# A change to a kernel

A Trainium2 kernel in raw Bass. Each change is traced through the code before it is run; then its result is given, and at the end why.

## The inputs

From the reference program:

~~~python
kernel_name = 'mk_gnn_ffn_d1_gnn_r8_61dbb5'
~~~

The reference program's inputs, by name, type and shape:

~~~text
x: float32 [1250, 512]
src: int32 [41250]
dst: int32 [41250]
L0_gnn_W1: float32 [128, 512]
L0_gnn_b1: float32 [128]
L0_gnn_W2: float32 [64, 128]
L0_gnn_b2: float32 [64]
L0_gnn_Wd1: float32 [128, 64]
L0_gnn_bd1: float32 [128]
L0_gnn_Wd2: float32 [256, 128]
L0_gnn_bd2: float32 [256]
L0_gnn_Wd3: float32 [512, 256]
L0_gnn_bd3: float32 [512]
L0_ffn_expert_weights: float32 [512, 2]
L0_ffn_expert_indices: int32 [512, 2]
L0_ffn_w1: float32 [8, 512, 256]
L0_ffn_w2: float32 [8, 256, 512]
~~~

## The kernel

This version passes the check below. Parts that the changes do not touch are left out, as marked.

~~~python
from contextlib import ExitStack
import concourse.bass as bass
from concourse import mybir
ALU = mybir.AluOpType
ACT = mybir.ActivationFunctionType
AX = mybir.AxisListType
F32 = mybir.dt.float32
BF16 = mybir.dt.bfloat16
FP16 = mybir.dt.float16
F32R = mybir.dt.float32r
I32 = mybir.dt.int32
P = 128
# ... lines 13 to 15 left out
def gnn_moe(nc, x, src, dst, W1T, b1, W2T, b2, Wd1T, bd1, Wd2T, bd2, Wd3T, bd3, gate_w, gate_i,
# ... lines 17 to 24 left out
    CH = ceil_div(N, P)
    TAIL = N - (CH - 1) * P
    NP = CH * P
    TC = T // P
# ... lines 29 to 42 left out
    NPW = NP + 24
# ... lines 44 to 49 left out
    NWIN = ceil_div(NP, SLOW)
# ... lines 51 to 56 left out
    assert CH * WIDE_LAST <= 512 and T % P == 0 and ROWS <= P and N + WIDE_LAST <= NPW and NWIN * SLOW == NP and STEP * CH <= 256
# ... lines 58 to 66 left out
    FINAL = [NBATCH - 1 - (NP - WIDE_LAST - P * (c + 1)) // ADVANCE for c in range(CH - 1)]
    COUNTED = [b + BUILD_BANKS - 1 for b in FINAL[0:EARLY]]
    assert FULL_BATCHES % BUILD_BANKS == 0 and JUDGED < PROJECTED[2] < COUNTED[0] and COUNTED[-1] < FULL_BATCHES
    SPANS = [(a, min(512, NP - a)) for a in range(0, NP, 512)]
    CHUNKS = [(a // P, (a + n) // P) for a, n in SPANS]
    assert len(SPANS) == 3 and SPANS[0][1] == T
    ctx = ExitStack()
    with ctx:
# ... lines 75 to 83 left out
        bank = [ctx.enter_context(nc.psum_tensor(f"bank{i}", [P, 512], F32)) for i in range(8)]
# ... lines 85 to 101 left out
        at2, at2_r = sb2("at2", [P, CH, NP], BF16, "at2_r")
        at_flat = at[:, :, :].rearrange("p c n -> p (c n)").bitcast(F32)
        at2_flat = at2[:, :, :].rearrange("p c n -> p (c n)").bitcast(F32)
# ... lines 105 to 107 left out
        hi_row = at2_flat[0:ROWS, 2 * rowlen:3 * rowlen].bitcast(I32)
        lo_row = at2_flat[0:ROWS, 3 * rowlen:3 * rowlen + rowlen // 2].bitcast(BF16)
        key_row = at2_flat[0:ROWS, 3 * rowlen + rowlen // 2:4 * rowlen].bitcast(BF16)
        carry_row = at2_flat[0:ROWS, 4 * rowlen:4 * rowlen + P // 2].bitcast(BF16)
        falls = at2_flat[0:ROWS, 5 * rowlen:6 * rowlen]
        frow = at2_flat[0:ROWS, 6 * rowlen:8 * rowlen].rearrange("p (k e) -> p k e", k=2)
        y1t = at2_flat[:, 0:NP]
        y2t = at2_flat[:, NP:3 * NP].rearrange("p (k n) -> p k n", k=2)
        W_HI = 3
        w1_len, w2_len = KD * FF, KF * D
        w_hi = at_r[:, 0:W_HI * (w1_len + w2_len)].rearrange("p (b n) -> p b n", b=W_HI)
        w_hi_more = at2_r[:, 4 * D:4 * D + w1_len + w2_len]
        hidden = at2_r[:, 0:4 * KF * T].rearrange("p (b h k t) -> p b h k t", b=2, h=2, k=KF)
        w1_lo = ew1_r[:, :].rearrange("p (e k n) -> p e k n", e=NE, k=KD)
        w2_lo = ew2_r[:, :].rearrange("p (e k n) -> p e k n", e=NE, k=KF)
        RING_LEN = max(RING * BATCH * (P + COLS), 5 * NP + J * SLOTS)
        ring, ring_r = sb2("ring", [P, RING_LEN], BF16, "ring_r")
        n_src = RING * BATCH * P
        hot_src = ring[:, 0:n_src].rearrange("p (r t n) -> p r t n", r=RING, t=BATCH)
        hot_dst = ring[:, n_src:n_src + RING * BATCH * COLS].rearrange("p (r t n) -> p r t n", r=RING, t=BATCH)
        part = ring[:, 0:3 * NP].rearrange("p (k c n) -> p k c n", k=3, c=CH)
        rest = ring[:, 3 * NP:5 * NP].bitcast(F32).rearrange("p (c n) -> p c n", c=CH)
        part2 = ring[:, 0:NP].rearrange("p (c n) -> p c n", c=CH)
        part3 = ring[:, NP:2 * NP].rearrange("p (c n) -> p c n", c=CH)
        rest2 = rest[:, :, 0:LAT]
        H_RAW = 3
        ring_flat = ring[:, :].bitcast(F32)
        xn2t_lo = ring_r[:, 0:KD * T].rearrange("p (k t) -> p k t", k=KD)
        h_raw = ring_flat[:, KD * T:KD * T + H_RAW * T].rearrange("p (b t) -> p b t", b=H_RAW)
        TP = NBATCH * BATCH
        lo2 = sb("lo2", [P, TP, 2], FP16)
        key2 = sb("key2", [P, TP, 2], FP16)
        hot_carry = sb("hot_carry", [P, FULL_BATCHES, CH], BF16)
        next_first = sb("next_first", [ROWS, 1], I32)
        first_f = sb("first_f", [ROWS, ROWG + 1])
        last_f = sb("last_f", [ROWS, ROWG + 1])
        firsts = sb("firsts", [1, NBATCH * BG])
        column_i = sb("column_i", [1, NBATCH], I32)
        lowest = sb("lowest", [1, NBATCH])
        shift = sb("shift", [1, NBATCH * BG])
        PACKED_BITS = 6
        PACKED = 1 << PACKED_BITS
        WORDS = 1
        kept_shift = sb("kept_shift", [1, NBATCH * BG])
        high_pair = sb("high_pair", [1, NBATCH])
        carry2 = sb("carry2", [P, FULL_BATCHES, 2], FP16)
        shift_i = sb("shift_i", [1, NBATCH * WORDS], I32)
        NV = 3 * ROWG + 2
        viol = sb("viol", [ROWS, NV])
        NZ = FULL_BATCHES + 3
        first_viol = sb("first_viol", [1, NZ + NV])
        n_viol = sb("n_viol", [1, 1])
        slow_i = sb("slow_i", [1, 1], I32)
        base_t = sb("base_t", [P, 1])
        xnt, xnt_r = sb2("xnt", [P, KD, NP], F32, "xnt_r")
        xnt_flat = xnt[:, :, :].rearrange("p k n -> p (k n)")
        h1t = xnt_flat[:, 0:NP]
        zt = xnt_flat[:, NP:2 * NP]
        xg_t = xnt_r[:, 2 * NP:2 * NP + 4 * KD * SLOTS].rearrange("p (b k h t) -> p b k h t", b=2, h=2, k=KD)
        xn2t = xnt_r[:, 2 * NP:2 * NP + KD * T].rearrange("p (k t) -> p k t", k=KD)
        dinv_row = xnt_flat[:, 2 * NP:3 * NP]
        xn = sb("xn", [P, 2, D])
        SWEPT = 4
        sweep = xn[:, :, :].rearrange("p a n -> p (a n)").bitcast(BF16).rearrange("p (i n) -> p i n", i=SWEPT)
        XG = 3
        xg = ring_flat[:, 0:XG * 2 * D].rearrange("p (b h n) -> p b h n", b=XG, h=2)
        hs_raw = ring_flat[:, XG * 2 * D:XG * 2 * D + KF * SLOTS].rearrange("p (k t) -> p k t", k=KF)
        hs_part = ring_flat[:, XG * 2 * D + KF * SLOTS:XG * 2 * D + 2 * KF * SLOTS].rearrange("p (k t) -> p k t", k=KF)
        hs = at2_r[:, 4 * NP:4 * NP + 4 * KF * SLOTS].rearrange("p (b h k t) -> p b h k t", b=2, h=2, k=KF)
        x2_more = at2_flat[:, 3 * NP:3 * NP + 2 * D].rearrange("p (b n) -> p b n", b=2)
        KEPT = 3
        y_out = [at2_flat[:, o:o + 2 * D].rearrange("p (h n) -> p h n", h=2) for o in (0, 2 * D, 8 * D)]
        rank_hot = ring[:, 5 * NP:5 * NP + J * SLOTS].rearrange("p (j n) -> p j n", j=J)
        skey = xn[:, :, :].rearrange("p a n -> p (a n)")[:, 0:3 * TP].rearrange("p (k t) -> p k t", k=3)
        hi_win = ring_flat[:, BATCH * P // 2:BATCH * P // 2 + TP]
        iota_slots = sb("iota_slots", [P, SLOTS], FP16)
        iota_dst = sb("iota_dst", [P, COLS], FP16)
        iota_chunk = sb("iota_chunk", [P, CH], FP16)
        before = sb("before", [P, P], BF16)
        VALUES = 5
        value = sb("value", [P, J, VALUES], BF16)
        chosen_value = sb("chosen_value", [P, J, VALUES, NE], BF16)
        repeats = sb("repeats", [P, TC])
# ... lines 191 to 281 left out
        s_hsb = sem("s_hsb")
# ... lines 283 to 303 left out
        s_p1 = sem("s_p1")
        s_p2 = sem("s_p2")
        s_agg1 = sem("s_agg1")
        s_agg1s = sem("s_agg1s")
# ... lines 308 to 312 left out
        s_q1 = sem("s_q1")
        s_q2 = sem("s_q2")
        s_q2_pad = sem("s_q2_pad")
        s_agg2 = sem("s_agg2")
# ... lines 317 to 382 left out
        def by_tile(of, a, b):
            return of[:, a * ROWT:b * ROWT].rearrange("p (r t) k -> p t r k", t=ROWT)
        def by_row(of, a, b):
            return of[:, 0:TILES].rearrange("p (t r) -> p t r", t=ROWT)[:, :, a:b].unsqueeze(3).to_broadcast(
# ... lines 387 to 406 left out
        def own_blocks(of, width):
            step = width + P
            flat = of[:, :, :].rearrange("p c n -> p (c n)")
# ... lines 410 to 419 left out
        def _(sp):
# ... lines 421 to 457 left out
            with sp.If(dense != 0):
# ... lines 459 to 465 left out
            with sp.If(sparse != 0):
                for i, rows in enumerate((xn, x2_more)):
# ... lines 468 to 476 left out
        def _(pool):
# ... lines 478 to 489 left out
            nc.gpsimd.iota(lowest[:, :], pattern=[[ADVANCE, NBATCH]], base=NP - WIDE_LAST - ADVANCE * (NBATCH - 1),
# ... lines 491 to 514 left out
            pool.wait_ge(s_shift, 1)
            nc.gpsimd.tensor_scalar(first_viol[:, 0:FULL_BATCHES], shift[:, BG - 1:FULL_BATCHES * BG:BG],
                                    float(WIDE - WINDOW), None, ALU.is_gt).then_inc(s_first_viol, 1)
            nc.gpsimd.tensor_scalar(first_viol[:, FULL_BATCHES:FULL_BATCHES + 1], shift[:, GROUPS - 1:GROUPS],
                                    float(WIDE - WINDOW), None, ALU.is_gt).then_inc(s_first_viol, 1)
            nc.gpsimd.tensor_scalar(first_viol[:, FULL_BATCHES + 1:FULL_BATCHES + 2], firsts[:, 0:1],
                                    0.0, None, ALU.is_gt).then_inc(s_first_viol, 1)
            nc.gpsimd.tensor_scalar(first_viol[:, FULL_BATCHES + 2:FULL_BATCHES + 3],
                                    firsts[:, FULL_BATCHES * BG:FULL_BATCHES * BG + 1],
                                    float(NP - WIDE_LAST), None, ALU.is_lt).then_inc(s_first_viol, 1)
            nc.gpsimd.iota(expert_no[:, :], pattern=[[1, NE]], base=0, channel_multiplier=0,
                           allow_small_or_imprecise_dtypes=True).then_inc(s_const, 1)
            nc.gpsimd.iota(value[:, :, 0], pattern=[[0, J]], base=1, channel_multiplier=1,
                           allow_small_or_imprecise_dtypes=True).then_inc(s_const, 1)
            nc.gpsimd.iota(value[:, :, 1].rearrange("p (c k) -> p c k", k=TOPK), pattern=[[P, TC], [0, TOPK]], base=0,
                           channel_multiplier=0, allow_small_or_imprecise_dtypes=True).then_inc(s_const, 1)
            nc.gpsimd.iota(slot_no[:, :, :].rearrange("p i (a b) -> p i a b", b=2), pattern=[[P, 2], [0, NE // 2], [SLOTS, 2]],
                           base=0, channel_multiplier=1, allow_small_or_imprecise_dtypes=True).then_inc(s_const, 1)
            nc.gpsimd.memset(slot[:, 1], 0.0).then_inc(s_const, 1)
            nc.gpsimd.memset(chosen2[:, J], 0.0).then_inc(s_const, 1)
            nc.gpsimd.affine_select(out=before[:, :], in_=ones_bf[:, :], compare_op=ALU.is_gt, fill=0.0, base=0,
                                    pattern=[[1, P]], channel_multiplier=-1).then_inc(s_const, 1)
            nc.gpsimd.memset(b2_sb[:, :], 0.0).then_inc(s_const, 1)
            pool.wait_ge(s_agg1, len(SPANS))
            nc.gpsimd.memset(part3[:, :, LAT:], 0.0).then_inc(s_q2_pad, 1)
            dense, sparse = is_path(pool, 0), is_path(pool, 1)
            pool.wait_ge(s_ew, 16 * 2 * NE)
            pool.wait_ge(s_agg2, len(SPANS))
            for e in range(2):
                for w, hi in zip(weights(e), weights_hi(e)):
                    nc.gpsimd.tensor_copy(hi, w).then_inc(s_whi, 1)
            with pool.If(sparse != 0):
                def gather(e):
                    if e >= XG:
                        pool.wait_ge(s_xgT, 2 * (e - XG + 1))
                    nc.gpsimd.indirect_dma_start(xg[:, e % XG, 0], None, x2_rows,
                                                 bass.IndirectOffsetOnAxis(from_i[:, 0, e:e + 1].bitcast(mybir.dt.uint32), 0)
                                                 ).then_inc(s_gathered[e % XG], 16)
                    nc.gpsimd.indirect_dma_start(xg[0:MORE, e % XG, 1], None, x2_rows,
                                                 bass.IndirectOffsetOnAxis(from_i[0:MORE, 1, e:e + 1].bitcast(mybir.dt.uint32), 0)
                                                 ).then_inc(s_gathered[e % XG], 16)
                def add_to_tokens(e):
                    for i, n, ready, earlier in ((0, P, s_y, e - 2), (1, MORE, s_y_more, e - 1)):
                        if earlier >= 0:
                            pool.wait_ge(s_added[earlier % 2], 32 * (earlier // 2 + 1))
                        pool.wait_ge(ready, e + 1)
                        nc.gpsimd.indirect_dma_start(out,
                                                     bass.IndirectOffsetOnAxis(to_i[0:n, i, e:e + 1].bitcast(mybir.dt.uint32), 0),
                                                     y_out[e % KEPT][0:n, i], None, compute_op=ALU.add
# ... lines 564 to 574 left out
            with pool.If(dense != 0):
# ... lines 576 to 581 left out
        def _(dve):
# ... lines 583 to 600 left out
            v.scalar_tensor_tensor(lo_row, hi_row, -float(P // STEP), i_src, ALU.mult, ALU.add).then_inc(s_lo_row, 1)
            dve.wait_ge(s_first_f, 1)
            for g in range(ROWG):
                v.scalar_tensor_tensor(key_row[:, g * glen:(g + 1) * glen], i_dst[:, g * glen:(g + 1) * glen], first_f[:, g:g + 1],
                                       hi_row[:, g * glen:(g + 1) * glen], ALU.subtract, ALU.add).then_inc(s_key_row, 1)
            def keep_keys(a, b):
                return v.tensor_copy(by_tile(key2, a, b), by_row(bank[3], a, b))
            def one_hots(slot, lo, key, tiles=BATCH):
                for hot, of, n, lanes in ((hot_src, lo, P, iota_slots), (hot_dst, key, COLS, iota_dst)):
                    last = v.tensor_tensor(hot[:, slot, 0:tiles].rearrange("p t (n a) -> p t n a", a=2),
                                           lanes[:, 0:n].rearrange("p (n a) -> p n a", a=2).unsqueeze(1)
                                           .to_broadcast([P, tiles, n // 2, 2]),
                                           of.unsqueeze(2).to_broadcast([P, tiles, n // 2, 2]),
# ... lines 614 to 617 left out
            v.scalar_tensor_tensor(carry_row, i_dst[:, rowlen - P:], first_f[:, ROWG:], hi_row[:, rowlen - P:],
                                   ALU.subtract, ALU.add).then_inc(s_carry_row, 1)
# ... lines 620 to 630 left out
            link(v.scalar_tensor_tensor(high_pair[:, :], kept[3], float(PACKED), kept[2], ALU.mult, ALU.add))
            v.scalar_tensor_tensor(shift_i[:, :], high_pair[:, :], float(PACKED), kept[1], ALU.mult, ALU.add).then_inc(s_first, 1)
# ... lines 633 to 637 left out
            for b in range(NBATCH):
# ... lines 639 to 661 left out
                if b == CENTRED:
                    dve.wait_ge(s_colsum, 1)
                    v.scalar_tensor_tensor(w1c[:, :, 0:HID], bank[7][:, 0:HID].unsqueeze(1).to_broadcast([P, KD, HID]),
                                           -1.0 / D, w1t_sb[:, :, :], ALU.mult, ALU.add).then_inc(s_w1c, 1)
            slow = is_slow(dve)
            with dve.If(slow != 0):
# ... lines 668 to 672 left out
                v.memset(skey[:, 0, TILES:TP], -float(2 * NP)).then_inc(s_gen_begin, 1)
                v.memset(hi_win[:, TILES:TP], 0.0).then_inc(s_gen_begin, 1)
                dve.wait_ge(s_gen_rowT, 1)
                for to, of in ((skey[:, 0], bank[0]), (hi_win, bank[1])):
                    v.tensor_copy(to[:, 0:TILES].rearrange("p (r t) -> p t r", t=ROWT),
                                  of[:, 0:TILES].rearrange("p (t r) -> p t r", t=ROWT)).then_inc(s_gen_begin, 1)
                dve.wait_ge(s_gen_begin, 5)
                steps = 7
                with dve.Fori(0, NWIN) as w:
# ... lines 682 to 689 left out
                    again(v.scalar_tensor_tensor(skey[:, 1], skey[:, 1], 1.0, hi_win, ALU.add, ALU.add))
                    again(v.tensor_tensor(skey[:, 1], skey[:, 1], skey[:, 2], ALU.mult))
                    again(v.tensor_scalar(key2[:, :, :], skey[:, 1].unsqueeze(2).to_broadcast([P, TP, 2]), -1.0, None, ALU.add))
                    v.tensor_scalar(base_t[:, :], base_t[:, :], float(SLOW), None, ALU.add).then_inc(s_gen_dve, 1)
                    with dve.Fori(0, NBATCH) as b:
                        dve.wait_ge(s_gen_dve, w * steps + steps)
                        dve.wait_ge(s_gen_used, w * NBATCH + b + 1)
                        one_hots(0, lo2[:, bass.ds(b * BATCH, BATCH)], key2[:, bass.ds(b * BATCH, BATCH)]).then_inc(s_gen_ready, 1)
                    dve.wait_ge(s_gen_at, w + 1)
                    v.tensor_tensor(at2[:, :, bass.ds(w * SLOW, SLOW)],
                                    bank[0][:, 0:COLS].rearrange("p (c n) -> p c n", c=CH)[:, :, 0:SLOW],
                                    at[:, :, bass.ds(w * SLOW, SLOW)], ALU.subtract).then_inc(s_gen_at2, 1)
                dve.wait_ge(s_gen_at2, NWIN)
                dve.wait_ge(s_deg, 1)
                kept = ring[:, 0:NP].rearrange("p (c n) -> p c n", c=CH)
                swaps = list(zip(own_blocks(at, NPW), own_blocks(at2, NP), (kept[:, 0:CH - 1], kept[:, CH - 1:])))
# ... lines 706 to 715 left out
            def add_own(blocks):
                n = blocks.shape[1]
                return v.tensor_tensor(blocks, blocks, ident_bf[:, :].unsqueeze(1).to_broadcast([P, n, P]), ALU.add)
            dve.wait_ge(s_hsb, CH)
# ... lines 720 to 723 left out
            def degree_roots(a, b, of):
                link(v.tensor_scalar(deg_std[:, 0, a:b], of[:, a:b], 1.0, None, ALU.add))
                v.scalar_tensor_tensor(deg_std[:, 1, a:b], var[:, a:b], EPS, deg_std[:, 0, a:b], ALU.add,
# ... lines 727 to 740 left out
            for i, (a, b) in enumerate(HALVES):
                for c in range(a, b):
                    dve.wait_ge(s_p0, c + 1)
                    last = v.scalar_tensor_tensor(rest[:, c], h_sb[:, c, 0:HID], norm_col[:, c:c + 1], part[:, 0, c],
                                                  ALU.mult, ALU.subtract)
                last.then_inc(s_r0, 1)
            for i, (a, b) in enumerate(HALVES):
                dve.wait_ge(s_p1, i + 1)
                v.tensor_tensor(part[:, 2, a:b], rest[:, a:b], part[:, 1, a:b], ALU.subtract).then_inc(s_p2, 1)
# ... lines 750 to 754 left out
            for k in range(TOPK):
                last = v.scalar_tensor_tensor(late[:, :, k], gif[:, :, 1 - k], 1.0, gif[:, :, k], ALU.add, ALU.is_equal)
# ... lines 757 to 765 left out
            v.tensor_tensor(weight[:, :, 0], weight[:, :, 0], gw_sb[:, :, 0], ALU.add)
# ... lines 767 to 787 left out
            v.tensor_tensor(loads[:, 0], loads[:, 0], loads[:, 1], ALU.add)
            route(v.tensor_reduce(rank2[:, :, :], ranks[:, :, :, :], AX.X, ALU.add))
            v.tensor_reduce(load[:, 1:2], loads[:, 0], AX.X, ALU.max)
            route(v.scalar_tensor_tensor(rank[:, :], late_j, float(SLOTS - 1), rank2[:, :, 0], ALU.mult, ALU.add))
# ... lines 792 to 799 left out
            def scale_sum1(i):
                a, n = SPANS[i]
                dve.wait_ge(s_dinv_row, i + 1)
                dve.wait_ge(s_agg1, i + 1)
                v.tensor_tensor(h1t[:, a:a + n], bank[4 + i][:, 0:n], dinv_row[:, a:a + n], ALU.mult).then_inc(s_agg1s, 1)
            def scale_h2(i):
                a, b = CHUNKS[i]
                dve.wait_ge(s_h2, i + 1)
                v.tensor_tensor(g2[:, a:b], bank[H2_BANK[i]][:, 0:(b - a) * LAT].rearrange("p (c n) -> p c n", n=LAT),
                                dinv_col[:, a:b].unsqueeze(2).to_broadcast([P, b - a, LAT]), ALU.mult).then_inc(s_g2, 1)
            def rest_h2(i):
                a, b = CHUNKS[i]
                dve.wait_ge(s_g2, i + 1)
                dve.wait_ge(s_q0, i + 1)
                v.tensor_tensor(rest2[:, a:b], g2[:, a:b], part2[:, a:b, 0:LAT], ALU.subtract).then_inc(s_q0r, 1)
            def third_h2(i):
                a, b = CHUNKS[i]
                dve.wait_ge(s_q0r, i + 1)
                dve.wait_ge(s_q1, i + 1)
                v.tensor_tensor(part3[:, a:b, 0:LAT], rest2[:, a:b], part2[:, a:b, LAT:2 * LAT], ALU.subtract).then_inc(s_q2, 1)
            def add_bias(a, b):
# ... lines 821 to 838 stand in the diff
            v.tensor_copy(slot[0:MORE, 1].rearrange("p v e -> p (v e)"),
                          bank[0][0:MORE, VALUES * NE:2 * VALUES * NE]).then_inc(s_slots, 1)
            dve.wait_ge(s_slots, 2)
            v.tensor_tensor(slot_weight[:, :, :], slot[:, :, 2], slot[:, :, 3], ALU.add).then_inc(s_slots, 1)
            v.tensor_scalar(slot_free[:, :, :], slot[:, :, 0], 0.0, None, ALU.is_equal).then_inc(s_slots, 1)
            v.tensor_tensor(slot_token[:, :, :], slot[:, :, 0], slot[:, :, 1], ALU.add).then_inc(s_slots, 1)
            dve.wait_ge(s_slots, 5)
            v.tensor_tensor(slot_weight[:, :, :], slot_weight[:, :, :], slot[:, :, 4], ALU.add).then_inc(s_slot_weight, 1)
            v.scalar_tensor_tensor(slot_token[:, :, :], slot_free[:, :, :], float(T + 1), slot_token[:, :, :],
                                   ALU.mult, ALU.add).then_inc(s_slots, 1)
            v.tensor_tensor(slot_free[:, :, :], slot_free[:, :, :],
                            slot_no[:, :, :], ALU.mult).then_inc(s_slots, 1)
            dve.wait_ge(s_slots, 7)
            v.tensor_scalar(from_i[:, :, :], slot_token[:, :, :], -1.0, None, ALU.add).then_inc(s_from_i, 1)
# ... lines 853 to 862 stand in the diff
            def second_parts(e, slots=W_HI, only=None):
                for i, (w, hi, lo) in enumerate(zip(weights(e), weights_hi(e, slots), weights_lo(e))):
                    if only is not None and i != only:
                        continue
                    v.tensor_tensor(lo, w, hi.bitcast(F32), ALU.subtract).then_inc(s_wlo, 1)
            def hidden_rest(i):
                e, k = divmod(i, KF)
                dve.wait_ge(s_hhi, i + 1)
                v.tensor_tensor(hidden[:, e % 2, 1, k], h_raw[:, i % H_RAW], hidden[:, e % 2, 0, k].bitcast(F32),
                                ALU.subtract).then_inc(s_hlo, 1)
            def tokens_rest(c):
                dve.wait_ge(s_xn2t, c + 1)
                v.tensor_tensor(xn2t_lo[:, :, c * P:(c + 1) * P], bank[2 + c % 2][:, :].rearrange("p (k n) -> p k n", k=KD),
                                xn2t[:, :, c * P:(c + 1) * P].bitcast(F32), ALU.subtract).then_inc(s_xn2l, 1)
            def sum_rows(c):
                dve.wait_ge(s_xb, c + 1)
                dve.wait_ge(s_d3, c + 1)
                v.tensor_tensor(x_sb[:, c], x_sb[:, c], bank[4 + c % 4][:, 0:D], ALU.add).then_inc(s_x2, 1)
            for c in range(CH - 1):
# ... lines 882 to 894 left out
                if c == TC - 1:
                    dve.wait_ge(s_rstd2, 2)
                    for t in range(2, TC):
                        v.tensor_scalar(normal(t), x_sb[:, t], rstd[:, 0, t:t + 1], rstd[:, 1, t:t + 1], ALU.mult,
                                        ALU.add).then_inc(s_xn2_more, 1)
# ... lines 900 to 903 left out
            with dve.If(sparse != 0):
# ... lines 905 to 910 left out
                def sum_hidden(e):
# ... lines 912 to 914 left out
                    for m in range(KF):
                        dve.wait_ge(s_hs_part, KF * e + m + 1)
                        v.tensor_tensor(hs_raw[:, m], bank[2 + m][:, 0:SLOTS], hs_part[:, m],
                                        ALU.add).then_inc(s_hs_sum, 1)
# ... lines 919 to 943 left out
            with dve.If(dense != 0):
# ... lines 945 to 951 left out
                v.tensor_tensor(gate[:, :, :], gate_part[:, 0], gate_part[:, 1], ALU.add).then_inc(s_gate, 1)
# ... lines 953 to 957 left out
                for e in range(NE):
                    if e + 2 < NE:
                        weights_rest(e + 2)
                    for c in range(TC):
# ... lines 962 to 965 left out
                        v.scalar_tensor_tensor(x_sb[:, c], bank[4 + i % 4][:, 0:D], gate[:, c, e:e + 1], x_sb[:, c],
                                               ALU.mult, ALU.add).then_inc(s_acc, 1)
# ... lines 968 to 970 left out
        def _(act):
# ... lines 972 to 1002 left out
            def keep_h(c):
                act.wait_ge(s_h, c + 1)
                nc.scalar.copy(h_sb[:, c], bank[6][:, 0:HID + 1]).then_inc(s_hsb, 1)
            def columns(b, n, wide=WIDE):
                return nc.values_load_multi_w_load_instructions(
                    column_i[0:1, bass.ds(b, n)], engines=[act.engine], min_val=0, max_val=NPW - wide,
                    skip_runtime_bounds_check_because="columns are kept in the matrix when they are made")[1]
            def place(b, j, column, wide=WIDE):
# ... lines 1011 to 1013 left out
                nc.scalar.copy(at[:, :, bass.ds(column, wide)],
                               bank[j][:, 0:CH * wide].rearrange("p (c n) -> p c n", c=CH)).then_inc(s_placed, 1)
            act.wait_ge(s_column, 1)
            for b in range(FULL_BATCHES):
                if b % BUILD_BANKS == 0:
                    column = columns(b, BUILD_BANKS)
                if b == FULL_BATCHES - 1:
                    last_column = columns(FULL_BATCHES, 1, WIDE_LAST)[0]
                    slow = is_slow(act)
# ... lines 1023 to 1034 left out
            with act.If(slow != 0):
                with act.Fori(0, NWIN) as w:
                    act.wait_ge(s_gen_sum, w + 1)
                    nc.scalar.copy(at[:, :, bass.ds(w * SLOW, SLOW)],
# ... lines 1039 to 1044 left out
            act.wait_ge(s_hsb, CH)
            for c in range(CH):
                if c == SECOND_ROOTS:
                    take_roots(1, EARLY, CH)
                if c == EARLY:
                    act.wait_ge(s_dinv, 2)
                nc.scalar.activation(part[:, 0, c], h_sb[:, c, 0:HID], ACT.Copy, scale=norm_col[:, c:c + 1]).then_inc(s_p0, 1)
            for i, (a, b) in enumerate(HALVES):
                act.wait_ge(s_r0, i + 1)
                nc.scalar.copy(part[:, 1, a:b], rest[:, a:b]).then_inc(s_p1, 1)
            for i, (a, n) in enumerate(SPANS):
                act.wait_ge(s_dinvT, i + 1)
                nc.scalar.copy(dinv_row[:, a:a + n], bank[i][:, 0:n]).then_inc(s_dinv_row, 1)
            def finish_h1(i):
                a, n = SPANS[i]
                act.wait_ge(s_agg1s, i + 1)
                nc.scalar.activation(h1t[:, a:a + n], h1t[:, a:a + n], ACT.Relu, bias=b1_sb[:, :]).then_inc(s_h1t, 1)
            def first_h2(i):
                a, b = CHUNKS[i]
                act.wait_ge(s_g2, i + 1)
                nc.scalar.copy(part2[:, a:b, 0:LAT], h_sb[:, a:b, 0:LAT]).then_inc(s_q0, 1)
            def second_h2(i):
                a, b = CHUNKS[i]
# ... lines 1068 to 1080 stand in the diff
                act.wait_ge(s_agg2s, i + 1)
                nc.scalar.activation(zt[:, a:a + n], zt[:, a:a + n], ACT.Identity, bias=b2_sb[:, :]).then_inc(s_zt, 1)
            def finish_y1(i):
                a, n = SPANS[i]
                act.wait_ge(s_d1, i + 1)
                nc.scalar.activation(y1t[:, a:a + n], bank[D1_BANK[i]][:, 0:n], ACT.Relu, bias=bd1_sb[:, :]).then_inc(s_y1, 1)
            def finish_y2(i):
                a, n = SPANS[i]
                for k in range(2):
                    act.wait_ge(s_d2, 2 * i + k + 1)
                    nc.scalar.activation(y2t[:, k, a:a + n], bank[D2_BANKS[i][k]][:, 0:n], ACT.Relu,
                                     bias=bd2_sb[:, k:k + 1]).then_inc(s_y2, 1)
            def normalise_tokens(c):
                nc.scalar.activation(normal(c), x_sb[:, c], ACT.Identity, scale=rstd[:, 0, c:c + 1],
                                     bias=rstd[:, 1, c:c + 1]).then_inc(s_xn2, 1)
            def keep_tokens(c):
                act.wait_ge(s_xn2T, c + 1)
                nc.scalar.copy(xn2t[:, :, c * P:(c + 1) * P],
                               bank[2 + c % 2][:, :].rearrange("p (k n) -> p k n", k=KD)).then_inc(s_xn2t, 1)
            dense, sparse = is_path(act, 0), is_path(act, 1)
# ... lines 1101 to 1119 left out
            with act.If(sparse != 0):
# ... lines 1121 to 1166 left out
            with act.If(dense != 0):
# ... lines 1168 to 1181 left out
        def _(pe):
            mm = nc.tensor.matmul
            pe.wait_ge(s_early, NEARLY)
            for i in range(WARM):
                mm(bank[i % BUILD_BANKS][:, 0:CH * WIDE], ones_bf[:, :], zeros_bf[:, 0:1].to_broadcast([P, CH * WIDE]),
# ... lines 1187 to 1189 left out
            for g in range(ROWG):
                last = mm(bank[1][0:1, g:GROUPS:ROWG], first_f[:, g:g + 1], ident[0:ROWS, 0:ROWS], start=True, stop=True)
            last.then_inc(s_firstT, 1)
            pe.wait_ge(s_lo_row, 1)
            for t in range(ROWT):
                last = mm(bank[2][:, t * ROWS:(t + 1) * ROWS], lo_row[:, t * P:(t + 1) * P], ident_bf[0:ROWS, 0:ROWS],
                          start=True, stop=True)
            last.then_inc(s_loT, 1)
            for t in range(ROWT):
                pe.wait_ge(s_key_row, t // GROUP + 1)
                last = mm(bank[3][:, t * ROWS:(t + 1) * ROWS], key_row[:, t * P:(t + 1) * P], ident_bf[0:ROWS, 0:ROWS],
# ... lines 1201 to 1203 left out
            mm(bank[6][:, 0:FULL_BATCHES], carry_row, ident_bf[0:ROWS, 1:2 * FULL_BATCHES:2],
               start=True, stop=True).then_inc(s_carryT, 1)
            def column_sums():
                pe.wait_ge(s_w1, 16)
                for k in range(KD):
                    last = mm(bank[7][:, 0:HID], one[:, 0:1].to_broadcast([P, P]), w1t_sb[:, k],
                              start=(k == 0), stop=(k == KD - 1))
                last.then_inc(s_colsum, 1)
            def sum_violations():
# ... lines 1213 to 1215 left out
                mm(bank[7][0:1, 256:256 + NV], one[0:ROWS, :], viol[:, :], start=True, stop=True).then_inc(s_violT, 1)
# ... lines 1217 to 1225 left out
            def project(c):
# ... lines 1227 to 1229 left out
                pe.wait_ge(s_hsb, c)
                for k in range(KD):
                    last = mm(bank[6][:, 0:HID + 1], xnt[:, k, c * P:(c + 1) * P], w1c[:, k],
                              start=(k == 0), stop=(k == KD - 1))
                last.then_inc(s_h, 1)
            def packed_shifts(b, n):
                return nc.values_load_multi_w_load_instructions(
                    shift_i[0:1, bass.ds(b * WORDS, n)], engines=[pe.engine], min_val=0, max_val=PACKED ** (BG - 1) - 1,
                    skip_runtime_bounds_check_because="shifts are kept in the window when they are made")[1]
            def sum_batch(b, j, words, wide=WIDE, tiles=BATCH):
# ... lines 1240 to 1245 left out
                if ends:
                    mm(acc, ident_bf[:, :], zeros_bf[:, 0:1].to_broadcast([P, CH * wide]), start=True, stop=False)
# ... lines 1248 to 1250 left out
                for t in range(tiles):
                    to = acc[:, :, bass.ds(shifts[t // GROUP - 1], WINDOW)] if t >= GROUP else acc[:, :, 0:WINDOW]
                    last = mm(to, hot_src[:, j, t], hot_dst[:, j, t], start=(t == 0 and not ends),
                              stop=(first and t == tiles - 1), skip_group_check=not ends)
                if not first:
                    if isinstance(b, int) and b == 1:
                        pe.wait_ge(s_carry, 1)
                    last = mm(acc[:, :, 0], hot_src[:, (j - 1) % RING, BATCH - 1],
                              hot_carry[:, bass.ds(b - 1, 1)].rearrange("p a c -> p (a c)"), start=False, stop=True,
                              skip_group_check=not ends)
                last.then_inc(s_summed, 1)
            def degrees(counts, c):
                for s in range(CH):
                    last = mm(bank[7][:, c:c + 1], counts[:, s, c * P:(c + 1) * P], ones_bf[:, 0:1],
                              start=(s == 0), stop=(s == CH - 1))
                return last
            def more_degrees(sums, counts, c):
                for s in range(CH):
                    last = mm(sums[:, bass.ds(c, 1)], counts[:, s, bass.ds(c * P, P)], ones_bf[:, 0:1],
                              start=False, stop=(s == CH - 1), skip_group_check=True)
                return last
            def clear_degrees(sums, a, b):
                mm(sums[:, a:b], ident_bf[:, :], zeros_bf[:, a:b], start=True, stop=True)
            pe.wait_ge(s_first, 1)
            for b in range(FULL_BATCHES):
# ... lines 1276 to 1279 left out
                if b == FULL_BATCHES - 2:
                    last_words = packed_shifts(FULL_BATCHES, 1)
                    slow = is_slow(pe)
# ... lines 1283 to 1299 left out
            with pe.If(slow != 0):
# ... lines 1301 to 1309 left out
                with pe.Fori(0, NWIN) as w:
                    pe.wait_ge(s_gen_free, w + 1)
                    mm(bank[0][:, 0:COLS], ident_bf[:, :], zeros_bf[:, :], start=True, stop=False)
                    with pe.Fori(0, NBATCH) as b:
                        pe.wait_ge(s_gen_ready, w * NBATCH + b + 1)
                        for t in range(BATCH):
                            last = mm(bank[0][:, 0:COLS], hot_src[:, 0, t], hot_dst[:, 0, t], start=False, stop=False)
                        last.then_inc(s_gen_used, 1)
                    mm(bank[0][:, 0:COLS], ident_bf[:, :], zeros_bf[:, :], start=False, stop=True).then_inc(s_gen_sum, 1)
                    pe.wait_ge(s_gen_at2, w + 1)
                    pe.sem_inc(s_gen_free, 1)
                clear_degrees(bank[7], 0, EARLY)
                with pe.Fori(0, EARLY) as c:
                    more_degrees(bank[7], at, c)
                    more_degrees(bank[7], at2, c)
                with pe.Fori(EARLY, CH) as c:
                    more_degrees(bank[1], at2, c)
            more_degrees(bank[1], at, EARLY)
            pe.wait_ge(s_placed, NBATCH)
            more_degrees(bank[1], at, CH - 1).then_inc(s_deg, 1)
            def spread_dinv():
                for i, (a, b) in enumerate(CHUNKS):
                    for c in range(a, b):
# ... lines 1333 to 1339 stand in the diff
                        a, n = SPANS[i]
# ... lines 1341 to 1368 stand in the diff
                    pe.wait_ge(s_p0, s + 1)
                else:
                    pe.wait_ge(s_p1 if k == 1 else s_p2, 1 if s < HALF else 2)
            def product_h2(i):
                a, b = CHUNKS[i]
                pe.wait_ge(s_h1t, i + 1)
                if i == 2:
                    pe.wait_ge(s_g2, 1)
                for c in range(a, b):
                    last = mm(bank[H2_BANK[i]][:, (c - a) * LAT:(c - a + 1) * LAT], h1t[:, c * P:(c + 1) * P], w2t_sb[:, :],
                              start=True, stop=True)
                last.then_inc(s_h2, 1)
            def rank_assignments():
                pe.wait_ge(s_chosen, 1)
                wide = 2 * NE
                mm(bank[7][:, 0:(J + 1) * wide], before[:, :], chosen2[:, :, :, :].rearrange("p j h e -> p (j h e)"),
                   start=True, stop=False)
                for j in range(J):
                    last = mm(bank[7][:, (j + 1) * wide:(J + 1) * wide].rearrange("p (a e) -> p a e", e=wide), ones_bf[:, :],
                              chosen2[:, j].rearrange("p h e -> p (h e)").unsqueeze(1).to_broadcast([P, J - j, wide]),
                              start=False, stop=(j == J - 1))
                last.then_inc(s_ranks, 1)
            def spread_and_rank():
                spread_dinv()
                rank_assignments()
            def rows_of_slots():
                pe.wait_ge(s_rank_hot, J)
                pe.wait_ge(s_value, 1)
                for a, b, at_col in ((0, P, 0), (P, SLOTS, VALUES * NE)):
                    for j in range(J):
# ... lines 1399 to 1411 stand in the diff
                    pe.wait_ge(s_q1, span + 1)
                else:
                    pe.wait_ge(s_q2, span + 1)
                    pe.wait_ge(s_q2_pad, 1)
            def decode1(i):
                a, n = SPANS[i]
                pe.wait_ge(s_zt, i + 1)
                if i == 2:
                    pe.wait_ge(s_y1, 1)
                mm(bank[D1_BANK[i]][:, 0:n], wd1t_sb[:, :], zt[:, a:a + n], start=True, stop=True).then_inc(s_d1, 1)
            def decode2(i):
                a, n = SPANS[i]
                pe.wait_ge(s_y1, i + 1)
                for k in range(2):
                    if i == 1:
                        pe.wait_ge(s_y2, k + 1)
                    mm(bank[D2_BANKS[i][k]][:, 0:n], wd2t_sb[:, k * P:(k + 1) * P], y1t[:, a:a + n], start=True,
                       stop=True).then_inc(s_d2, 1)
            def decode3(c):
                pe.wait_ge(s_y2, 2 * (c * P // 512) + 2)
                if c == 0:
                    pe.wait_ge(s_agg2s, len(SPANS))
                if c >= 4:
                    pe.wait_ge(s_x2, c - 3)
                for k in range(2):
                    last = mm(bank[4 + c % 4][:, 0:D], y2t[:, k, c * P:(c + 1) * P], wd3t_sb[:, k], start=(k == 0), stop=(k == 1))
                last.then_inc(s_d3, 1)
            def transpose_tokens(c):
                pe.wait_ge(s_xn2 if c < 2 else s_xn2_more, c % 2 + 1)
                if c < 2:
                    pe.wait_ge(s_y2, 6)
                else:
                    pe.wait_ge(s_xn2l, c - 1)
# ... lines 1445 to 1451 stand in the diff
                decode3(c)
            decode1(2)
            decode2(1)
            decode2(2)
            for c in range(TC, CH - 1):
                decode3(c)
            def product(acc, lhs, rhs, cuts):
                passes = [(k, a, b) for k in range(cuts) for a, b in ((0, 0), (0, 1), (1, 0))]
                for i, (k, a, b) in enumerate(passes):
                    last = mm(acc, lhs(a, k), rhs(b, k), start=(i == 0), stop=(i == len(passes) - 1))
                return last
            with pe.If(sparse != 0):
                def transpose_gathered(e):
                    pe.wait_ge(s_gathered[e % XG], 32 * (e // XG + 1))
                    for i in range(2):
                        if e >= 1:
                            pe.wait_ge(s_xg_lo, 2 * (e - 1) + i + 1)
                        for k in range(2 * i, 2 * i + 2):
                            o = (k - 2 * i) * SLOTS
# ... lines 1471 to 1474 left out
                def up_slots(e):
# ... lines 1476 to 1478 left out
                    for m in range(KF):
# ... lines 1480 to 1482 left out
                        for k in range(KD):
                            mm(acc[:, 0:2 * SLOTS], w1_hi[:, k, m * P:(m + 1) * P],
                               xg_t[:, e % 2, k].rearrange("p h t -> p (h t)"), start=(k == 0), stop=False)
                        for k in range(KD):
                            last = mm(acc[:, 0:SLOTS], w1_lo[:, e, k, m * P:(m + 1) * P], xg_t[:, e % 2, k, 0],
                                      start=False, stop=(k == KD - 1))
                        last.then_inc(s_up_sp, 1)
                def down_slots(e):
                    w2_hi = weights_hi(e, W_HI + 1)[1].rearrange("p (k n) -> p k n", k=KF)
                    pe.wait_ge(s_hs_lo, e + 1)
                    for i, (a, b) in enumerate(((0, P), (P, SLOTS))):
# ... lines 1494 to 1509 left out
            with pe.If(dense != 0):
# ... lines 1511 to 1559 left out
~~~

## The check

Each version is built for the chip and then run in the instruction-level simulator with its race detector on. The run must end, and the outputs must be finite and agree with the reference within bounds. A version can fail by a data race, a semaphore race, a deadlock, NaN or inf, wrong values, a read of memory that it has not written, or a refusal by the build. The simulator fills memory that was never written with NaN and refuses most reads of bytes that still belong to an earlier tile. The race detector takes semaphore waits and drains, with what follows from them, as order. Queue order serves between TensorE's matmuls and transposes, except in the row-tile case below; on another engine it does not order a compute instruction's write after an earlier compute instruction's read, whatever the distance. It also counts as data races, when nothing orders them, two engines on one PSUM bank and 32-partition quadrant, reads included; two matmuls from different row tiles of one tiling mode into one bank and quadrant; and two Pool instructions in which different Q7 cores both read or both write the same 16 partitions, the cores being counted from each operand's start partition. A wait on an engine's compute instruction covers its earlier compute instructions. Most reads of SBUF or PSUM bytes last written under another tensor's name are refused, padding included.

## Change 1, to the kernel above

~~~diff
--- before.py
+++ after.py
@@ -821,18 +821,17 @@
                 dve.wait_ge(s_wg, 16 * NWG)
                 for c in range(a, b):
                     v.tensor_tensor(x_sb[:, c], x_sb[:, c], bd3_sb[:, :], ALU.add).then_inc(s_xb, 1)
-            add_bias(0, TC)
             scale_sum1(0)
+            scale_h2(0)
+            rest_h2(0)
             scale_sum1(1)
-            scale_h2(0)
+            third_h2(0)
             scale_sum1(2)
-            rest_h2(0)
             scale_h2(1)
-            third_h2(0)
+            rest_h2(1)
             scale_h2(2)
-            rest_h2(1)
+            third_h2(1)
             rest_h2(2)
-            third_h2(1)
             third_h2(2)
             dve.wait_ge(s_rows_sum, 1)
             v.tensor_copy(slot[:, 0].rearrange("p v e -> p (v e)"), bank[0][:, 0:VALUES * NE]).then_inc(s_slots, 1)
@@ -853,10 +852,11 @@
             v.scalar_tensor_tensor(to_i[:, :, :], slot_token[:, :, :], -1.0, slot_free[:, :, :], ALU.add,
                                    ALU.add).then_inc(s_to_i, 1)
             dense, sparse = is_path(dve, 0), is_path(dve, 1)
-            add_bias(TC, CH)
+            add_bias(0, CH - 2)
             for i, (a, n) in enumerate(SPANS):
                 dve.wait_ge(s_agg2, i + 1)
                 v.tensor_tensor(zt[:, a:a + n], bank[4 + i][:, 0:n], dinv_row[:, a:a + n], ALU.mult).then_inc(s_agg2s, 1)
+            add_bias(CH - 2, CH)
             def weights_rest(e):
                 dve.wait_ge(s_whi, 2 * (e + 1))
                 second_parts(e)
@@ -1068,13 +1068,13 @@
                 act.wait_ge(s_q0r, i + 1)
                 nc.scalar.copy(part2[:, a:b, LAT:2 * LAT], rest2[:, a:b]).then_inc(s_q1, 1)
             finish_h1(0)
+            first_h2(0)
+            second_h2(0)
             finish_h1(1)
-            first_h2(0)
             finish_h1(2)
-            second_h2(0)
             first_h2(1)
+            second_h2(1)
             first_h2(2)
-            second_h2(1)
             second_h2(2)
             def finish_z(i):
                 a, n = SPANS[i]
@@ -1333,7 +1333,7 @@
                         last = mm(bank[i][:, (c - a) * P:(c - a + 1) * P], dinv_col[:, c:c + 1].to_broadcast([P, P]), ident[:, :],
                                   start=True, stop=True)
                     last.then_inc(s_dinvT, 1)
-            def neighbours(parts, wait_part, done, after_span, after_first=None):
+            def neighbours(parts, wait_part, done, after_pass, after_first=None, at_chunk=None):
                 last_k = len(parts) - 1
                 def add(k, s, spans):
                     for i in spans:
@@ -1341,28 +1341,30 @@
                         last = mm(bank[4 + i][:, 0:n], parts[k][:, s], at[:, s, a:a + n],
                                   start=(k == 0 and s == 0), stop=(k == last_k and s == CH - 1))
                     return last
-                for k in range(last_k):
-                    for s in range(CH):
-                        wait_part(k, s)
-                        add(k, s, range(len(SPANS)))
-                    if k == 0:
-                        with pe.If(slow != 0):
-                            for kk in range(len(parts)):
-                                wait_part(kk, CH - 1)
-                            with pe.Fori(0, CH) as s:
-                                for of in parts:
-                                    for i, (a, n) in enumerate(SPANS):
-                                        mm(bank[4 + i][:, 0:n], of.rearrange("p c n -> p (c n)")[:, bass.ds(s * P, P)],
-                                           at2[:, :, :].rearrange("p c n -> p (c n)")[:, bass.ds(s * NP + a, n)],
-                                           start=False, stop=False)
-                        if after_first:
-                            after_first()
+                for s in range(CH):
+                    if at_chunk:
+                        at_chunk(s)
+                    wait_part(0, s)
+                    add(0, s, range(len(SPANS)))
+                with pe.If(slow != 0):
+                    for kk in range(len(parts)):
+                        wait_part(kk, CH - 1)
+                    with pe.Fori(0, CH) as s:
+                        for of in parts:
+                            for i, (a, n) in enumerate(SPANS):
+                                mm(bank[4 + i][:, 0:n], of.rearrange("p c n -> p (c n)")[:, bass.ds(s * P, P)],
+                                   at2[:, :, :].rearrange("p c n -> p (c n)")[:, bass.ds(s * NP + a, n)],
+                                   start=False, stop=False)
+                if after_first:
+                    after_first()
                 for i in range(len(SPANS)):
-                    for s in range(CH):
-                        wait_part(last_k, s)
-                        last = add(last_k, s, [i])
-                    last.then_inc(done, 1)
-                    after_span(i)
+                    for k in range(1, last_k + 1):
+                        for s in range(CH):
+                            wait_part(k, s)
+                            last = add(k, s, [i])
+                        if k == last_k:
+                            last.then_inc(done, 1)
+                        after_pass(i, k)
             def wait_part1(k, s):
                 if k == 0:
                     pe.wait_ge(s_own, 1 if s < EARLY else 3)
@@ -1399,13 +1401,19 @@
                         last = mm(bank[0][0:b - a, at_col:at_col + VALUES * NE], rank_hot[:, j, a:b],
                                   chosen_value[:, j].rearrange("p v e -> p (v e)"), start=(j == 0), stop=(j == J - 1))
                 last.then_inc(s_rows_sum, 1)
-            neighbours([part[:, 0], part[:, 1], part[:, 2]], wait_part1, s_agg1,
-                       lambda i: product_h2(0) if i == 1 else None, spread_and_rank)
-            product_h2(1)
-            product_h2(2)
+            def second_layer(i, k):
+                if i == 1 and k == 1:
+                    product_h2(0)
+                if i == 2 and k == 2:
+                    product_h2(1)
+            neighbours([part[:, 0], part[:, 1], part[:, 2]], wait_part1, s_agg1, second_layer, spread_and_rank)
             dense, sparse = is_path(pe, 0), is_path(pe, 1)
             pe.wait_ge(s_dinv_row, len(SPANS))
             rows_of_slots()
+            pe.wait_ge(s_agg1s, len(SPANS))
+            def last_product(s):
+                if s == CHUNKS[2][0]:
+                    product_h2(2)
             def wait_part2(k, s):
                 span = s * P // 512
                 if k == 0:
@@ -1445,7 +1453,7 @@
                 for k in range(KD):
                     last = nc.tensor.transpose(bank[2 + c % 2][:, k * P:(k + 1) * P], normal(c)[:, k * P:(k + 1) * P], ident[:, :])
                 last.then_inc(s_xn2T, 1)
-            neighbours([part2, part3], wait_part2, s_agg2, lambda i: decode1(0) if i == 1 else None)
+            neighbours([part2, part3], wait_part2, s_agg2, lambda i, k: decode1(0) if i == 1 else None, at_chunk=last_product)
             decode2(0)
             decode1(1)
             for c in range(TC):
~~~

### Trace

1. The diff, hunk by hunk.
- DVE, before the slots: `add_bias(0, TC)` leaves; the scale/rest/third calls become sum(0), h2(0), rest(0), sum(1), third(0), sum(2), h2(1), rest(1), h2(2), third(1), rest(2), third(2). Touches `h1t`, `g2`, `rest2`, `part3`, banks 4 to 6 and `H2_BANK`.
- DVE, after `to_i`: `add_bias(0, CH - 2)` before the `zt` scaling and `add_bias(CH - 2, CH)` after it. Touches `x_sb`, `s_xb`.
- ACT: first_h2(0) and second_h2(0) now precede finish_h1(1); second_h2(1) precedes first_h2(2).
- PE, `neighbours`: pass 0 is still chunk by chunk with a new `at_chunk`; passes 1 to last now run inside each span; `after_pass(i, k)` replaces `after_span(i)`.
- PE, callers: product_h2(0) after span 1, pass 1; product_h2(1) after span 2, pass 2; product_h2(2) inside the second aggregation at chunk 8; new wait on `s_agg1s` of 3.
- PE, second call: decode1(0) now comes from a two-argument lambda.

2. Numbers. `SPANS[0][1] == T`, three spans of at most 512, so spans start at 0, 512 and 1024, and `CHUNKS` is (0,4), (4,8), (8,CH). TC is 4. `part = ring[:, 0:3 * NP]` with k=3 and c=CH gives rows of NP/CH = 128 elements. `part[:, 0]` is ring columns 0 to NP, `part[:, 1]` NP to 2NP, `part[:, 2]` 2NP to 3NP. `part2` is columns 0 to NP and `part3` is NP to 2NP. So `part2` lies on `part[:, 0]` and `part3` on `part[:, 1]`, in the same tensor `ring`.

3. PE order in the first aggregation, with last_k = 2. Pass 0 reads `part[:, 0]` for all chunks and spans, then the slow `If`, then spread and rank. Then:
- span 0: pass 1 reads `part[:, 1]` for s = 0..CH-1, pass 2 reads `part[:, 2]`, `s_agg1` = 1;
- span 1: pass 1, then product_h2(0), then pass 2, `s_agg1` = 2;
- span 2: pass 1 reads `part[:, 1]` again for all s, pass 2, `s_agg1` = 3, then product_h2(1).
In the old loop all pass 1 reads, for every span, preceded the first `s_agg1` increment. That is no longer so.

4. Can product_h2(0) in the middle of span 1 deadlock? It waits `s_h1t` of 1, from finish_h1(0), which waits `s_agg1s` of 1, from scale_sum1(0), which waits `s_agg1` of 1. PE raised that at the end of span 0. The cycle does not exist. The bank numbers in `H2_BANK` are on lines left out; the printed wait on `s_g2` of 1 for i == 2 remains.

5. Does first_h2(0) overwrite bytes still read? It writes `part2[:, 0:4, 0:LAT]`, on `part[:, 0]`. Its wait on `s_g2` of 1 follows `s_h2` of 1, raised by a PE matmul issued after all of pass 0 and after the slow branch. MATMULs complete in program order, as the Trainium skill states for TensorE, so every read of `part[:, 0]` is finished. second_h2(0) writes other columns of the same `part2`, later still. Both are ordered.

6. Does third_h2(0) overwrite bytes still read? It writes `part3[:, a:b, 0:LAT]` for chunks 0 to 3, i.e. the first LAT elements of `part[:, 1, 0..3]`. The reads in question are span 2, pass 1: `parts[k][:, s]` with k = 1, s = 0..3, stationary operands into bank 6.
DVE reaches the write through these waits:
- scale_sum1(0): `s_agg1` of 1;
- scale_h2(0): `s_h2` of 1, raised after span 1, pass 1;
- rest_h2(0): `s_g2`, `s_q0` of 1;
- scale_sum1(1): `s_agg1` of 2, the end of span 1, pass 2;
- third_h2(0): `s_q0r` of 1 and `s_q1` of 1.
`s_q1` comes from second_h2(0), which waits only for `s_q0r`; ACT has waited for nothing of PE beyond what gave `s_h1t` = 1 and `s_g2` = 1. The wait `s_agg1` of 3 sits in scale_sum1(2), one call after the write.

7. Is there a reverse order, reads before write, by any other path? The last PE event known to DVE is the end of span 1. PE issues span 2, pass 1 afterwards and waits for nothing from third_h2; `wait_part1(1, s)` asks only for `s_p1`, long reached. A shared queue does not join PE and DVE. Thus the write and the reads of `part[:, 1, 0..3]` are unordered in both directions. Bytes overlap exactly, on all 128 partitions. The race exists on every schedule, whichever access lands first; if the write wins, span 2 also takes wrong second parts.

8. The pad memset `part3[:, :, LAT:]` on Pool waits `s_agg1` of len(SPANS) = 3, so it is closed. Only the DVE write lost its cover.

9. Second aggregation. Pass 0 writes banks 4 to 6 with start at s = 0. DVE reads of these banks in scale_sum1 are closed by `pe.wait_ge(s_agg1s, len(SPANS))`. Chunk 8 calls product_h2(2), needing `s_h1t` of 3 and `s_g2` of 1. Chunks 4 to 7 need `s_q0` of 2: first_h2(1) after scale_h2(1), after `s_h2` of 2 from product_h2(1), which is earlier on PE. DVE blocks at scale_h2(2) only after rest_h2(1), and ACT has second_h2(1) before first_h2(2). No cycle.

10. Bias. The two calls cover chunks 0 to CH-1 once, in order, so `sum_rows(c)` with `s_xb` of c + 1 keeps its meaning. PE decode3 is later than `s_agg2`, and nothing in the printed lines makes the add wait on decode, so no cycle arises.

11. Weighing. Deadlock is excluded on the printed waits, and the bias move is sound. The certain fault is third_h2(0) against the span 2, pass 1 matmul reads of the same `ring` bytes, with only `s_agg1` of 2 between. Wrong values would be a consequence of one timing; the unordered pair itself comes first. The forecast is a data race report.

Verdict before the run: it fails with a data race (chance of passing: 4 in 100).

### Result

The version failed with a data race.

~~~text
RaceCondition: Single-core race (core 0)
WRITE(ring) without proper synchronization with prior op READ(ring) which is PE instruction #665, but this WRITE is only synchronized with PE instructions through #664.
Prior Instruction I-4175 :  PE Matmult wait:S[s_p1]>=1 out=[dt.float32@bank6_set:[[512, 128], [1, 256]]] in=[dt.bfloat16@at_set+1024:[[13040, 128], [1, 256]], dt.bfloat16@ring_set+1280:[[7680, 128], [1, 128]]] start_tensor_calc=False stop_tensor_calc=False tile_size=(128, 128) tile_position=(0, 0) 
Current Instruction I-783 : DVE TensorTensor wait:S[s_q1]>=1 out=[dt.bfloat16@ring_set+1280:[[7680, 128], [128, 4], [1, 64]]] in=[dt.float32@ring_set+1920:[[3840, 128], [128, 4], [1, 64]], dt.bfloat16@ring_set+64:[[7680, 128], [128, 4], [1, 64]]] op=AluOpType.subtract  update:S[s_q2]++1
~~~

## Trying a fix

Step 6 found this fault: I-783 is `third_h2(0)`, writing from `ring_set+1280`, and I-4175, PE #665 into bank6, is span 2's second-part read there. DVE is covered only through #664. The write needs `s_agg1` of 3, which `scale_sum1(2)` already waits for, so it must follow that call.

~~~diff
--- before.py
+++ after.py
@@ -826,6 +826,6 @@
             rest_h2(0)
             scale_sum1(1)
+            scale_sum1(2)
             third_h2(0)
-            scale_sum1(2)
             scale_h2(1)
             rest_h2(1)
~~~

The wait for `s_agg1` of 3 now precedes every `third_h2` write, and covers all reads of `part[:, 1]`. PE reaches that count needing only `s_h1t` of 1, so no wait cycle arises. `rest_h2(1)` still precedes `scale_h2(2)`, which lets PE reach the product at chunk 8. The remaining risk is a hidden fault in the moved `product_h2(2)` or bias calls, whose banks and neighbours are partly left out. Chance of passing: 85 in 100.

The patched version passed the check.

The pass confirms that the race is gone in the simulator and that the patched order ends; the patched version was not run on a chip. The patch cures the fault. It gives up `third_h2(0)` ahead of span 2's scaling. "must follow that call" is too strong: a wait in place for `s_agg1` of 3 would also order it. "needing only `s_h1t` of 1" is false: PE also waits for `s_chosen`, `s_p1` and `s_p2`.

## Why change 1 failed

The rule comes from the check's text and the message: a DVE write that has to come after PE reads of the same bytes must be ordered after all of them, by semaphore waits or drains and what follows from them. The old kernel was protected more than once: among others, pass 1 of all spans preceded the first `s_agg1` increment, and `scale_sum1(2)` preceded `third_h2(0)`.

The Trainium skill's overview says engines run in parallel and unsynced access to the same memory is a real hazard, so a chip has it too. Wrong values are possible there; which access would land first on a chip was not tried.

The trace in hindsight. The forecast before the first run was right, by the right cause. Steps 6 and 7 decided it. Two statements are false. The first is in step 7: "Bytes overlap exactly". The write takes 64 of the 128 elements in each of four chunks, while the reads take all 128. The second is step 9's "Chunks 4 to 7 need `s_q0` of 2": in `wait_part2` the line right after `if k == 0:` is `pe.wait_ge(s_q1, span + 1)`, so that wait asks for `s_q1` of 2, from `second_h2(1)`; `s_q0` of 2 is reached on the way, through `rest_h2(1)`, but is not enough. Its conclusion still holds, because `rest_h2(1)` precedes `scale_h2(2)` and `second_h2(1)` precedes `first_h2(2)`. The failing run got past step 4's `product_h2(0)` but stopped before step 9's deadlock question; the patched version ends, with the same PE order and one pair of DVE calls swapped. The runs showed no second fault.

To carry over. When passes over an aliased operand are moved inside a span loop, find its new last read and check that every later writer of those bytes is ordered after it, by a semaphore value raised after the read, directly or through other waits, or by a drain, especially if that writer was also moved earlier.
